# LSTM-with-residual kernel: partition-major x, h0 and output layout, recurrent-weight splitting moved from VectorE to ScalarE and GpSimd, input products spread earlier, unwaited increments dropped

A Trainium2 kernel in raw Bass, reviewed for correctness before it was run.

## The reference

~~~python
import numpy as np
import jax
import jax.numpy as jnp
def _softmax(x, axis=-1):
    return jax.nn.softmax(x, axis=axis)
def _gelu(x):
    return jax.nn.gelu(x, approximate=True)
def _silu(x):
    return jax.nn.silu(x)
def _sigmoid(x):
    return jax.nn.sigmoid(x)
def _layernorm(x, axis=-1, eps=1e-05):
    m = jnp.mean(x, axis=axis, keepdims=True)
    v = jnp.var(x, axis=axis, keepdims=True)
    return (x - m) / jnp.sqrt(v + eps)
def _scatter_add(tgt, idx, src, axis=0):
    return tgt.at[idx].add(src)
def _segment_sum(src, seg, n):
    return jax.ops.segment_sum(src, seg, n)
kernel_name = 'mk_cond_resid_d1_seqx_r4_c7ddbc'
def setup_inputs(seed: int=0):
    np.random.seed(seed)
    _w = jnp.asarray
    def _rec_inputs():
        import jax
        import jax.numpy as jnp
        _rk = jax.random.key(seed)
        x = -0.000125 + 0.9999 * jax.random.normal(jax.random.fold_in(_rk, 1), (2, 1024, 256), jnp.float32)
        _lenS = 1024 - jax.random.randint(jax.random.fold_in(_rk, 7), (2,), 0, max(1, 1024 // 4) + 1, jnp.int32)
        _lenS2 = 1024 - jax.random.randint(jax.random.fold_in(_rk, 8), (2,), 0, max(1, 1024 // 4) + 1, jnp.int32)
        cond_1024 = -0.00493535 + 1.00056 * jax.random.normal(jax.random.fold_in(_rk, 11), (2, 256), jnp.float32)
        return (x, cond_1024)
    x, cond_1024 = _rec_inputs()
    def _L0_cond_setup():
        import jax, jax.numpy as jnp
        import numpy as np
        N, T, D, H = (64, 128, 256, 256)
        def lstm_scan(x, h0, Wx, Wh, b):
            xW = jnp.einsum('ntd,dg->ntg', x, Wx) + b
            Hdim = h0.shape[1]
            c0 = jnp.zeros_like(h0)
            def step(carry, xw_t):
                prev_h, prev_c = carry
                a = xw_t + prev_h @ Wh
                i = jax.nn.sigmoid(a[:, :Hdim])
                f = jax.nn.sigmoid(a[:, Hdim:2 * Hdim])
                o = jax.nn.sigmoid(a[:, 2 * Hdim:3 * Hdim])
                g = jnp.tanh(a[:, 3 * Hdim:])
                next_c = f * prev_c + i * g
                next_h = o * jnp.tanh(next_c)
                return ((next_h, next_c), next_h)
            _, hs = jax.lax.scan(step, (h0, c0), jnp.swapaxes(xW, 0, 1))
            return jnp.swapaxes(hs, 0, 1)
        key = jax.random.key(seed)
        k1, k2, k3, k4 = jax.random.split(key, 4)
        x = jax.random.normal(k1, (N, T, D), dtype=jnp.float32)
        h0 = jax.random.normal(k2, (N, H), dtype=jnp.float32)
        Wx = jax.random.normal(k3, (D, 4 * H), dtype=jnp.float32) / np.sqrt(D)
        Wh = jax.random.normal(k4, (H, 4 * H), dtype=jnp.float32) / np.sqrt(H)
        b = jnp.zeros((4 * H,), dtype=jnp.float32)
        return {'x': x, 'h0': h0, 'Wx': Wx, 'Wh': Wh, 'b': b}
    _L0_cond_all = _L0_cond_setup()
    _L0_cond_in = {k: v for k, v in _L0_cond_all.items() if k in ('Wx', 'Wh', 'b')}
    del _L0_cond_all
    return {'x': x, 'cond_1024': cond_1024, 'L0_cond_Wx': _L0_cond_in['Wx'], 'L0_cond_Wh': _L0_cond_in['Wh'], 'L0_cond_b': _L0_cond_in['b']}
def reference(x, cond_1024, L0_cond_Wx, L0_cond_Wh, L0_cond_b):
    import jax
    import jax.numpy as jnp
    def _L0_cond_ref(x, h0, Wx, Wh, b):
        import jax, jax.numpy as jnp
        import numpy as np
        N, T, D, H = (64, 128, 256, 256)
        def lstm_scan(x, h0, Wx, Wh, b):
            xW = jnp.einsum('ntd,dg->ntg', x, Wx) + b
            Hdim = h0.shape[1]
            c0 = jnp.zeros_like(h0)
            def step(carry, xw_t):
                prev_h, prev_c = carry
                a = xw_t + prev_h @ Wh
                i = jax.nn.sigmoid(a[:, :Hdim])
                f = jax.nn.sigmoid(a[:, Hdim:2 * Hdim])
                o = jax.nn.sigmoid(a[:, 2 * Hdim:3 * Hdim])
                g = jnp.tanh(a[:, 3 * Hdim:])
                next_c = f * prev_c + i * g
                next_h = o * jnp.tanh(next_c)
                return ((next_h, next_c), next_h)
            _, hs = jax.lax.scan(step, (h0, c0), jnp.swapaxes(xW, 0, 1))
            return jnp.swapaxes(hs, 0, 1)
        return lstm_scan(x, h0, Wx, Wh, b)
    x = x + _L0_cond_ref(x, cond_1024, L0_cond_Wx, L0_cond_Wh, L0_cond_b)
    return x
_drawn_inputs = setup_inputs
def setup_inputs(seed=0):
    import zlib
    import numpy as np
    out = dict(_drawn_inputs(seed))
    spreads = {'L0_cond_b': (0.0, 0.1)}
    factors = {}
    for name, (base, spread) in spreads.items():
        noise = np.random.default_rng([zlib.crc32(name.encode()), seed]).standard_normal(out[name].shape)
        drawn = base * np.exp(spread * noise) if base else spread * noise
        out[name] = jnp.asarray(drawn.astype(out[name].dtype))
    for name, factor in factors.items():
        out[name] = (out[name] * factor).astype(out[name].dtype)
    return out
~~~

## The kernel before

This version passed the check below.

~~~python
from contextlib import ExitStack
import concourse.bass as bass
from concourse import mybir
F32 = mybir.dt.float32
F16 = mybir.dt.float16
BF16 = mybir.dt.bfloat16
I32 = mybir.dt.int32
ALU = mybir.AluOpType
ACT = mybir.ActivationFunctionType
AX = mybir.AxisListType
RMAX = bass.bass_isa.ReduceOp.max
P = 128
U = 16
AHEAD = 2
GATES = [2, 0, 1, 3]
O, I, F, G = range(4)
H_BITS = 14
W_TOP = 14
X_PARTS = 3
LEAST = 2.0 ** -46
def stores(groups):
    return [groups // 2, groups // 4, groups // 8, groups // 8 - 2, 2]
def lstm_residual(nc, x_t, h0_t, w_x, w_h, bias, out_t):
    D, T, B = x_t.shape
    H = h0_t.shape[0]
    KD, M = D // P, H // P
    C = M * 4
    R = T // U
    UB = U * B
    with ExitStack() as ctx:
        def sb(name, shape, dt=F32):
            return ctx.enter_context(nc.sbuf_tensor(name, shape, dt))
        def bank(name):
            return ctx.enter_context(nc.psum_tensor(name, [P, 512], F32))
        def sem(name):
            return ctx.enter_context(nc.semaphore(name))
        def sems(name):
            return [sem(f"{name}{m}") for m in range(M)]
        x_sb = sb("x_sb", [P, KD, T, B])
        wx_sb = sb("wx_sb", [P, KD, 4 * H])
        wh_sb = sb("wh_sb", [P, M, 4 * H])
        w_hi = sb("w_hi", [P, M, 4 * H], F16)
        w_lo = sb("w_lo", [P, M, 4 * H], F16)
        w_scaled = sb("w_scaled", [P, M, 4 * H])
        bias_sb = sb("bias_sb", [P, C])
        w_max = sb("w_max", [P, 1])
        w_top = sb("w_top", [P, 1])
        scale_w = sb("scale_w", [P, 1])
        scale_a = sb("scale_a", [P, 1])
        unscale = sb("unscale", [P, 1])
        xw_sb = sb("xw_sb", [P, R, C, U, X_PARTS, B], BF16)
        xw_whole = sb("xw_whole", [P, C, U, B])
        xw_left = sb("xw_left", [P, C, U, B])
        ident = sb("ident", [P, P], BF16)
        h0_sb = sb("h0_sb", [P, M, B])
        h_parts = sb("h_parts", [P, 2, M, 2, B], F16)
        h_ring = sb("h_ring", [P, U, M, B])
        acts = sb("acts", [P, 2, M, 5, B])
        o_gate = sb("o_gate", [P, 2, M, B])
        prods = sb("prods", [P, 2, M, 2, B])
        out_sb = sb("out_sb", [P, M, T, B])
        gate_ps = [[bank(f"gate_ps{p}{m}") for m in range(M)] for p in range(2)]
        chain_ps = [bank(f"chain_ps{m}") for m in range(M)]
        xw_ps = bank("xw_ps")
        sums = [chain_ps[m][:, 0:4 * B] for m in range(M)]
        cell = [chain_ps[m][:, 16:16 + B] for m in range(M)]
        tanh_c = [chain_ps[m][:, 32:32 + B] for m in range(M)]
        x_in = sem("x_in")
        x_rest_in = sem("x_rest_in")
        wx_in = sem("wx_in")
        bias_in = sem("bias_in")
        wh_in = sem("wh_in")
        h0_in = sem("h0_in")
        ident_made = sem("ident_made")
        w_max_done = sem("w_max_done")
        w_top_done = sem("w_top_done")
        scales_done = sem("scales_done")
        wx_halved = sem("wx_halved")
        bias_scaled = sem("bias_scaled")
        wh_halved = sem("wh_halved")
        w_cut = sem("w_cut")
        h0_scaled = sem("h0_scaled")
        cleared = sem("cleared")
        xw_done = sem("xw_done")
        xw_whole_done = sem("xw_whole_done")
        xw_part0_done = sem("xw_part0_done")
        xw_left_done = sem("xw_left_done")
        xw_part1_done = sem("xw_part1_done")
        xw_cut = sem("xw_cut")
        gates_done = sems("gates_done")
        sums_done = sems("sums_done")
        acts_done = sems("acts_done")
        prods_done = sems("prods_done")
        c_done = sems("c_done")
        c_kept = sems("c_kept")
        o_done = sems("o_done")
        tanh_c_done = sems("tanh_c_done")
        h_hi_done = sems("h_hi_done")
        h_done = sems("h_done")
        h_lo_done = sems("h_lo_done")
        out_done = sem("out_done")
        out_stored = sem("out_stored")
        block = ctx.enter_context(nc.Block())
        @block.sync
        def _(sp):
            x_v = x_t.rearrange("(k p) t b -> p k t b", p=P)
            first = AHEAD * U
            sp.dma_start(wh_sb[:], w_h.rearrange("(k p) n -> p k n", p=P)).then_inc(wh_in, 16)
            sp.dma_start(wx_sb[:], w_x.rearrange("(k p) n -> p k n", p=P)).then_inc(wx_in, 16)
            sp.dma_start(x_sb[:, :, 0:first], x_v[:, :, 0:first]).then_inc(x_in, 16)
            sp.dma_start(bias_sb[:], bias).then_inc(bias_in, 16)
            sp.dma_start(h0_sb[:], h0_t.rearrange("(m p) b -> p m b", p=P)).then_inc(h0_in, 16)
            sp.dma_start(x_sb[:, :, first:], x_v[:, :, first:]).then_inc(x_rest_in, 16)
            out_v = out_t.rearrange("(m p) t b -> p m t b", p=P)
            done = 0
            for n, groups in enumerate(stores(R)):
                sp.wait_ge(out_done, done + groups)
                ts = slice(done * U, (done + groups) * U)
                sp.dma_start(out_v[:, :, ts], out_sb[:, :, ts]).then_inc(out_stored, 16)
                done += groups
            sp.wait_ge(out_stored, 16 * (n + 1))
        @block.gpsimd
        def _(pool):
            pool.memset(ident[:], 0.0).then_inc(ident_made, 1)
            pool.wait_ge(ident_made, 1)
            pool.affine_select(out=ident[:], in_=ident[:], compare_op=ALU.not_equal, fill=1.0, base=0,
                               pattern=[[-1, P]], channel_multiplier=1).then_inc(ident_made, 1)
            pool.wait_ge(w_max_done, 1)
            pool.partition_all_reduce(w_top[:], w_max[:], P, RMAX).then_inc(w_top_done, 1)
        def w_tile(w, m, g, k):
            at = GATES[g] * H + m * P
            return w[:, k, at:at + P]
        def step_ps(p, m):
            return gate_ps[p][m][:, 0:4 * X_PARTS * B].rearrange("p (g s b) -> p g s b", g=4, s=X_PARTS)
        @block.tensor
        def _(pe):
            def put_inputs(p, r, u):
                for m in range(M):
                    pe.matmul(step_ps(p, m), ident[:], xw_sb[:, r, 4 * m:4 * m + 4, u],
                              start=True, stop=False, skip_group_check=True)
            def low_weights(p, k, m):
                h = h_parts[:, 1 - p, k, 0, :]
                for g in range(4):
                    pe.matmul(step_ps(p, m)[:, g, 0, :], w_tile(w_lo, m, g, k), h,
                              start=False, stop=False, skip_group_check=True)
            def high_weights(p, k, m):
                h = h_parts[:, 1 - p, k]
                for g in range(4):
                    mm = pe.matmul(step_ps(p, m)[:, g, 0:2], w_tile(w_hi, m, g, k), h,
                                   start=False, stop=(k == M - 1), skip_group_check=True)
                return mm
            def input_product(chunk, k, ts, n):
                m, g = divmod(chunk, 4)
                return pe.matmul(xw_ps[:, chunk * n * B:(chunk + 1) * n * B], w_tile(wx_sb, m, g, k),
                                 x_sb[:, k, ts, :], start=(k == 0), stop=(k == KD - 1))
            def step(r, u, inputs):
                p = (u + 1) % 2
                if u == U - 1:
                    pe.wait_ge(xw_cut, r + 2)
                put_inputs(p, r + (u + 1) // U, (u + 1) % U)
                if inputs:
                    if u == 0:
                        pe.wait_ge(xw_whole_done, r + AHEAD)
                    if u < C * KD:
                        mm = input_product(u // KD, u % KD, bass.ds((r + AHEAD) * U, U), U)
                    if u == min(C * KD, U) - 1:
                        mm.then_inc(xw_done, 1)
                pe.wait_ge(h_hi_done[0], r * U + u + 1)
                low_weights(p, 0, 0)
                low_weights(p, 0, 1)
                pe.wait_ge(h_hi_done[1], r * U + u + 1)
                low_weights(p, 1, 0)
                pe.wait_ge(h_lo_done[0], r * U + u + 1)
                high_weights(p, 0, 0)
                high_weights(p, 0, 1)
                pe.wait_ge(h_lo_done[1], r * U + u + 1)
                high_weights(p, 1, 0).then_inc(gates_done[0], 1)
                low_weights(p, 1, 1)
                high_weights(p, 1, 1).then_inc(gates_done[1], 1)
            pe.wait_ge(wx_halved, 1)
            pe.wait_ge(x_in, 16)
            for chunk in range(C):
                for k in range(KD):
                    mm = input_product(chunk, k, slice(0, AHEAD * U), AHEAD * U)
            mm.then_inc(xw_done, 1)
            pe.wait_ge(ident_made, 2)
            pe.wait_ge(xw_cut, 1)
            pe.wait_ge(h0_scaled, 1)
            pe.wait_ge(wh_halved, 1)
            put_inputs(0, 0, 0)
            for m in range(M):
                for g in range(4):
                    for k in range(M):
                        mm = pe.matmul(step_ps(0, m)[:, g, 0, :], w_tile(wh_sb, m, g, k), h0_sb[:, k, :],
                                       start=False, stop=(k == M - 1), skip_group_check=True)
                mm.then_inc(gates_done[m], 1)
            pe.wait_ge(w_cut, 3)
            pe.wait_ge(x_rest_in, 16)
            with pe.Fori(0, R - AHEAD) as r:
                for u in range(U):
                    step(r, u, True)
            for t in range((R - AHEAD) * U, T - 1):
                step(t // U, t % U, False)
        @block.scalar
        def _(act):
            act.preload_act_table(ACT.Tanh)
            act.wait_ge(scales_done, 2)
            unscale_reg = act.alloc_register("unscale_reg")
            act.load(unscale_reg, unscale[0:1, 0:1].bitcast(I32))
            def gates(p, m, t):
                act.wait_ge(sums_done[m], t + 1)
                act.activation(acts[:, p, m, 0:4, :], sums[m], ACT.Tanh, scale=unscale_reg)\
                   .then_inc(acts_done[m], 1)
            def out_gate(p, m, t):
                act.wait_ge(acts_done[m], t + 1)
                act.activation(o_gate[:, p, m], acts[:, p, m, O], ACT.Copy, scale=2.0 ** (H_BITS - 1),
                               bias=2.0 ** (H_BITS - 1)).then_inc(o_done[m], 1)
            def cell_tanh(p, m, t):
                act.wait_ge(c_done[m], t + 1)
                act.activation(tanh_c[m], cell[m], ACT.Tanh, scale=0.5).then_inc(tanh_c_done[m], 1)
            with act.Fori(0, R) as r:
                for u in range(U):
                    p, t = u % 2, r * U + u
                    gates(p, 0, t)
                    gates(p, 1, t)
                    out_gate(p, 0, t)
                    cell_tanh(p, 0, t)
                    out_gate(p, 1, t)
                    cell_tanh(p, 1, t)
        @block.vector
        def _(dve):
            dve.wait_ge(wh_in, 16)
            dve.tensor_reduce(w_max[:], wh_sb[:], AX.XY, ALU.max, apply_absolute_value=True)\
               .then_inc(w_max_done, 1)
            dve.wait_ge(wx_in, 16)
            dve.tensor_scalar(wx_sb[:, :, 0:3 * H], wx_sb[:, :, 0:3 * H], 0.5, None, ALU.mult)\
               .then_inc(wx_halved, 1)
            dve.memset(acts[:, 0, :, 4, :], 0.0).then_inc(cleared, 1)
            dve.wait_ge(w_max_done, 1)
            dve.tensor_scalar(wh_sb[:, :, 0:3 * H], wh_sb[:, :, 0:3 * H], 0.5, None, ALU.mult)\
               .then_inc(wh_halved, 1)
            dve.wait_ge(w_top_done, 1)
            top_bits = w_top[:].bitcast(I32)
            dve.tensor_scalar(top_bits, top_bits, 0x7F800000, None, ALU.bitwise_and).then_inc(w_top_done, 1)
            dve.wait_ge(w_top_done, 2)
            dve.tensor_scalar(w_top[:], w_top[:], LEAST, None, ALU.max).then_inc(w_top_done, 1)
            dve.wait_ge(w_top_done, 3)
            dve.tensor_scalar(scale_w[:].bitcast(I32), top_bits, -1.0, float((254 + W_TOP) << 23),
                              ALU.mult, ALU.add).then_inc(scales_done, 1)
            dve.tensor_scalar(unscale[:], w_top[:], 2.0 ** -(W_TOP + H_BITS), None, ALU.mult)\
               .then_inc(scales_done, 1)
            dve.wait_ge(scales_done, 2)
            dve.tensor_scalar(scale_a[:], scale_w[:], 2.0 ** H_BITS, None, ALU.mult).then_inc(scales_done, 1)
            dve.wait_ge(scales_done, 3)
            dve.wait_ge(h0_in, 16)
            dve.tensor_scalar(h0_sb[:], h0_sb[:], scale_a[:, 0:1], None, ALU.mult).then_inc(h0_scaled, 1)
            dve.wait_ge(bias_in, 16)
            bias_v = bias_sb[:].rearrange("p (m g) -> p m g", m=M)
            dve.tensor_scalar(bias_v[:, :, 0:3], bias_v[:, :, 0:3], 0.5, scale_a[:, 0:1], ALU.mult, ALU.mult)\
               .then_inc(bias_scaled, 1)
            dve.tensor_scalar(bias_v[:, :, 3:4], bias_v[:, :, 3:4], scale_a[:, 0:1], None, ALU.mult)\
               .then_inc(bias_scaled, 1)
            dve.wait_ge(bias_scaled, 2)
            def input_whole(ps, r):
                dve.scalar_tensor_tensor(out=xw_whole[:].rearrange("p c u b -> p c (u b)"), in0=ps,
                                         scalar=scale_a[:, 0:1],
                                         in1=bias_sb[:].unsqueeze(2).to_broadcast([P, C, UB]),
                                         op0=ALU.mult, op1=ALU.add).then_inc(xw_whole_done, 1)
            whole, left = (a[:].rearrange("p c u b -> p (c u) b") for a in (xw_whole, xw_left))
            def input_part(r, part):
                return xw_sb[:, r].rearrange("p c u s b -> p (c u) s b")[:, :, part]
            def cut_part0(r):
                dve.wait_ge(xw_whole_done, r + 1)
                dve.tensor_copy(input_part(r, 0), whole).then_inc(xw_part0_done, 1)
            def cut_left(r):
                dve.wait_ge(xw_part0_done, r + 1)
                dve.tensor_tensor(left, whole, input_part(r, 0), ALU.subtract).then_inc(xw_left_done, 1)
            def cut_part1(r):
                dve.wait_ge(xw_left_done, r + 1)
                dve.tensor_copy(input_part(r, 1), left).then_inc(xw_part1_done, 1)
            def cut_part2(r):
                dve.wait_ge(xw_part1_done, r + 1)
                dve.tensor_tensor(input_part(r, 2), left, input_part(r, 1), ALU.subtract).then_inc(xw_cut, 1)
            CUTS = [cut_part0, cut_left, cut_part1, cut_part2]
            dve.wait_ge(xw_done, 1)
            first_ps = xw_ps[:, 0:C * AHEAD * UB].rearrange("p (c a n) -> p c a n", c=C, a=AHEAD)
            input_whole(first_ps[:, :, 0], 0)
            for cut in CUTS:
                cut(0)
            dve.wait_ge(xw_cut, 1)
            input_whole(first_ps[:, :, 1], 1)
            dve.wait_ge(wh_halved, 1)
            dve.tensor_scalar(w_scaled[:], wh_sb[:], scale_w[:, 0:1], None, ALU.mult).then_inc(w_cut, 1)
            dve.tensor_scalar(w_hi[:], wh_sb[:], scale_w[:, 0:1], None, ALU.mult).then_inc(w_cut, 1)
            dve.wait_ge(w_cut, 2)
            dve.tensor_tensor(w_lo[:], w_scaled[:], w_hi[:], ALU.subtract).then_inc(w_cut, 1)
            dve.wait_ge(cleared, 1)
            dve.wait_ge(x_in, 16)
            dve.wait_ge(x_rest_in, 16)
            def add_parts(p, m, t):
                dve.wait_ge(gates_done[m], t + 1)
                dve.tensor_reduce(sums[m].rearrange("p (g b) -> p g b", b=B),
                                  step_ps(p, m).rearrange("p g s b -> p g b s"), AX.X, ALU.add)\
                   .then_inc(sums_done[m], 1)
            def products(p, m, t):
                dve.wait_ge(acts_done[m], t + 1)
                dve.scalar_tensor_tensor(out=prods[:, p, m], in0=acts[:, p, m, I:F + 1], scalar=1.0,
                                         in1=acts[:, p, m, G:G + 2], op0=ALU.add, op1=ALU.mult)\
                   .then_inc(prods_done[m], 1)
            def new_cell(p, m, t):
                dve.wait_ge(prods_done[m], t + 1)
                dve.scalar_tensor_tensor(out=cell[m], in0=prods[:, p, m, 1], scalar=0.5,
                                         in1=prods[:, p, m, 0], op0=ALU.mult, op1=ALU.add)\
                   .then_inc(c_done[m], 1)
            def keep_cell(p, m):
                dve.scalar_tensor_tensor(out=acts[:, 1 - p, m, 4], in0=prods[:, p, m, 1], scalar=0.5,
                                         in1=prods[:, p, m, 0], op0=ALU.mult, op1=ALU.add)\
                   .then_inc(c_kept[m], 1)
            def h_high(u, p, m, t):
                dve.wait_ge(tanh_c_done[m], t + 1)
                dve.tensor_tensor(h_parts[:, p, m, 0], o_gate[:, p, m], tanh_c[m], ALU.mult)\
                   .then_inc(h_hi_done[m], 1)
            def h_whole(u, p, m):
                dve.tensor_tensor(h_ring[:, u, m], o_gate[:, p, m], tanh_c[m], ALU.mult)\
                   .then_inc(h_done[m], 1)
            def h_low(u, p, m, t):
                dve.wait_ge(h_done[m], t + 1)
                dve.tensor_tensor(h_parts[:, p, m, 1], h_ring[:, u, m], h_parts[:, p, m, 0], ALU.subtract)\
                   .then_inc(h_lo_done[m], 1)
            def group(r, inputs, cut_next):
                for u in range(U):
                    p, t = u % 2, r * U + u
                    add_parts(p, 0, t)
                    add_parts(p, 1, t)
                    products(p, 0, t)
                    new_cell(p, 0, t)
                    products(p, 1, t)
                    keep_cell(p, 0)
                    new_cell(p, 1, t)
                    keep_cell(p, 1)
                    h_high(u, p, 0, t)
                    h_whole(u, p, 0)
                    h_high(u, p, 1, t)
                    h_low(u, p, 0, t)
                    h_whole(u, p, 1)
                    h_low(u, p, 1, t)
                    if cut_next and u % 2 and u // 2 < len(CUTS):
                        CUTS[u // 2](r + 1)
                    if inputs and u == U - 1:
                        dve.wait_ge(xw_done, r + 2)
                        input_whole(xw_ps[:, 0:C * UB].rearrange("p (c n) -> p c n", c=C), r + AHEAD)
                for m in range(M):
                    dve.wait_ge(h_done[m], t + 1)
                    ins = dve.scalar_tensor_tensor(out=out_sb[:, m, bass.ds(r * U, U)], in0=h_ring[:, :, m, :],
                                                   scalar=2.0 ** -H_BITS, in1=x_sb[:, m, bass.ds(r * U, U)],
                                                   op0=ALU.mult, op1=ALU.add)
                ins.then_inc(out_done, 1)
            with dve.Fori(0, R - AHEAD) as r:
                group(r, True, True)
            for r in range(R - AHEAD, R):
                group(r, False, r + 1 < R)
def kernel(**inputs):
    import numpy as np
    import concourse.bacc as bacc
    from concourse.bass_utils import run_bass_kernel_spmd
    x = np.asarray(inputs["x"])
    arrays = {
        "x_t": np.ascontiguousarray(x.transpose(2, 1, 0)),
        "h0_t": np.ascontiguousarray(np.asarray(inputs["cond_1024"]).T),
        "w_x": np.ascontiguousarray(inputs["L0_cond_Wx"]),
        "w_h": np.ascontiguousarray(inputs["L0_cond_Wh"]),
        "bias": np.ascontiguousarray(np.asarray(inputs["L0_cond_b"]).reshape(4, -1, P)[GATES]
                                     .transpose(2, 1, 0).reshape(P, -1)),
    }
    nc = bacc.Bacc("TRN2", target_bir_lowering=False, num_devices=1)
    args = [nc.dram_tensor(n, a.shape, F32, kind="ExternalInput").ap() for n, a in arrays.items()]
    out = nc.dram_tensor("out_t", arrays["x_t"].shape, F32, kind="ExternalOutput").ap()
    lstm_residual(nc, *args, out)
    r = run_bass_kernel_spmd(nc, [arrays], core_ids=[0])
    return np.ascontiguousarray(r.results[0]["out_t"].transpose(2, 1, 0))
~~~

## The change

The host now lays out x, h0 and the output partition-first. Loads and stores become contiguous runs per partition, and the residual add for a group of 16 steps becomes one flat instruction over both halves of the hidden state. Scaling `wh_sb` and splitting it into fp16 high and low parts leaves VectorE: ScalarE makes `w_scaled` and `w_hi`, and GpSimd makes `w_lo`. The sixteen input products of a group finish one step earlier, so VectorE can evacuate them at step 14 instead of 15. Increments that no instruction waits on (`c_kept`, `o_done`) are removed.

~~~diff
--- before.py
+++ after.py
@@ -19,12 +19,12 @@
 X_PARTS = 3
 LEAST = 2.0 ** -46
 def stores(groups):
     return [groups // 2, groups // 4, groups // 8, groups // 8 - 2, 2]
-def lstm_residual(nc, x_t, h0_t, w_x, w_h, bias, out_t):
-    D, T, B = x_t.shape
-    H = h0_t.shape[0]
-    KD, M = D // P, H // P
+def lstm_residual(nc, x_p, h0_p, w_x, w_h, bias, out_p):
+    _, T, KD, B = x_p.shape
+    M = h0_p.shape[1]
+    H = M * P
     C = M * 4
     R = T // U
     UB = U * B
     with ExitStack() as ctx:
@@ -35,9 +35,9 @@
         def sem(name):
             return ctx.enter_context(nc.semaphore(name))
         def sems(name):
             return [sem(f"{name}{m}") for m in range(M)]
-        x_sb = sb("x_sb", [P, KD, T, B])
+        x_sb = sb("x_sb", [P, T, KD, B])
         wx_sb = sb("wx_sb", [P, KD, 4 * H])
         wh_sb = sb("wh_sb", [P, M, 4 * H])
         w_hi = sb("w_hi", [P, M, 4 * H], F16)
         w_lo = sb("w_lo", [P, M, 4 * H], F16)
@@ -57,9 +57,9 @@
         h_ring = sb("h_ring", [P, U, M, B])
         acts = sb("acts", [P, 2, M, 5, B])
         o_gate = sb("o_gate", [P, 2, M, B])
         prods = sb("prods", [P, 2, M, 2, B])
-        out_sb = sb("out_sb", [P, M, T, B])
+        out_sb = sb("out_sb", [P, T, M, B])
         gate_ps = [[bank(f"gate_ps{p}{m}") for m in range(M)] for p in range(2)]
         chain_ps = [bank(f"chain_ps{m}") for m in range(M)]
         xw_ps = bank("xw_ps")
         sums = [chain_ps[m][:, 0:4 * B] for m in range(M)]
@@ -77,9 +77,10 @@
         scales_done = sem("scales_done")
         wx_halved = sem("wx_halved")
         bias_scaled = sem("bias_scaled")
         wh_halved = sem("wh_halved")
-        w_cut = sem("w_cut")
+        w_hi_done = sem("w_hi_done")
+        w_lo_done = sem("w_lo_done")
         h0_scaled = sem("h0_scaled")
         cleared = sem("cleared")
         xw_done = sem("xw_done")
         xw_whole_done = sem("xw_whole_done")
@@ -91,10 +92,8 @@
         sums_done = sems("sums_done")
         acts_done = sems("acts_done")
         prods_done = sems("prods_done")
         c_done = sems("c_done")
-        c_kept = sems("c_kept")
-        o_done = sems("o_done")
         tanh_c_done = sems("tanh_c_done")
         h_hi_done = sems("h_hi_done")
         h_done = sems("h_done")
         h_lo_done = sems("h_lo_done")
@@ -102,22 +101,20 @@
         out_stored = sem("out_stored")
         block = ctx.enter_context(nc.Block())
         @block.sync
         def _(sp):
-            x_v = x_t.rearrange("(k p) t b -> p k t b", p=P)
             first = AHEAD * U
             sp.dma_start(wh_sb[:], w_h.rearrange("(k p) n -> p k n", p=P)).then_inc(wh_in, 16)
             sp.dma_start(wx_sb[:], w_x.rearrange("(k p) n -> p k n", p=P)).then_inc(wx_in, 16)
-            sp.dma_start(x_sb[:, :, 0:first], x_v[:, :, 0:first]).then_inc(x_in, 16)
+            sp.dma_start(x_sb[:, 0:first], x_p[:, 0:first]).then_inc(x_in, 16)
             sp.dma_start(bias_sb[:], bias).then_inc(bias_in, 16)
-            sp.dma_start(h0_sb[:], h0_t.rearrange("(m p) b -> p m b", p=P)).then_inc(h0_in, 16)
-            sp.dma_start(x_sb[:, :, first:], x_v[:, :, first:]).then_inc(x_rest_in, 16)
-            out_v = out_t.rearrange("(m p) t b -> p m t b", p=P)
+            sp.dma_start(h0_sb[:], h0_p).then_inc(h0_in, 16)
+            sp.dma_start(x_sb[:, first:], x_p[:, first:]).then_inc(x_rest_in, 16)
             done = 0
             for n, groups in enumerate(stores(R)):
                 sp.wait_ge(out_done, done + groups)
                 ts = slice(done * U, (done + groups) * U)
-                sp.dma_start(out_v[:, :, ts], out_sb[:, :, ts]).then_inc(out_stored, 16)
+                sp.dma_start(out_p[:, ts], out_sb[:, ts]).then_inc(out_stored, 16)
                 done += groups
             sp.wait_ge(out_stored, 16 * (n + 1))
         @block.gpsimd
         def _(pool):
@@ -126,8 +123,10 @@
             pool.affine_select(out=ident[:], in_=ident[:], compare_op=ALU.not_equal, fill=1.0, base=0,
                                pattern=[[-1, P]], channel_multiplier=1).then_inc(ident_made, 1)
             pool.wait_ge(w_max_done, 1)
             pool.partition_all_reduce(w_top[:], w_max[:], P, RMAX).then_inc(w_top_done, 1)
+            pool.wait_ge(w_hi_done, 2)
+            pool.tensor_tensor(w_lo[:], w_scaled[:], w_hi[:], ALU.subtract).then_inc(w_lo_done, 1)
         def w_tile(w, m, g, k):
             at = GATES[g] * H + m * P
             return w[:, k, at:at + P]
         def step_ps(p, m):
@@ -151,21 +150,22 @@
                 return mm
             def input_product(chunk, k, ts, n):
                 m, g = divmod(chunk, 4)
                 return pe.matmul(xw_ps[:, chunk * n * B:(chunk + 1) * n * B], w_tile(wx_sb, m, g, k),
-                                 x_sb[:, k, ts, :], start=(k == 0), stop=(k == KD - 1))
+                                 x_sb[:, ts, k, :], start=(k == 0), stop=(k == KD - 1))
             def step(r, u, inputs):
                 p = (u + 1) % 2
                 if u == U - 1:
                     pe.wait_ge(xw_cut, r + 2)
                 put_inputs(p, r + (u + 1) // U, (u + 1) % U)
                 if inputs:
                     if u == 0:
                         pe.wait_ge(xw_whole_done, r + AHEAD)
-                    if u < C * KD:
-                        mm = input_product(u // KD, u % KD, bass.ds((r + AHEAD) * U, U), U)
-                    if u == min(C * KD, U) - 1:
-                        mm.then_inc(xw_done, 1)
+                    for i in range(C * KD):
+                        if i * (U - 1) // (C * KD) == u:
+                            mm = input_product(i // KD, i % KD, bass.ds((r + AHEAD) * U, U), U)
+                            if i == C * KD - 1:
+                                mm.then_inc(xw_done, 1)
                 pe.wait_ge(h_hi_done[0], r * U + u + 1)
                 low_weights(p, 0, 0)
                 low_weights(p, 0, 1)
                 pe.wait_ge(h_hi_done[1], r * U + u + 1)
@@ -193,9 +193,9 @@
                     for k in range(M):
                         mm = pe.matmul(step_ps(0, m)[:, g, 0, :], w_tile(wh_sb, m, g, k), h0_sb[:, k, :],
                                        start=False, stop=(k == M - 1), skip_group_check=True)
                 mm.then_inc(gates_done[m], 1)
-            pe.wait_ge(w_cut, 3)
+            pe.wait_ge(w_lo_done, 1)
             pe.wait_ge(x_rest_in, 16)
             with pe.Fori(0, R - AHEAD) as r:
                 for u in range(U):
                     step(r, u, True)
@@ -203,9 +203,12 @@
                 step(t // U, t % U, False)
         @block.scalar
         def _(act):
             act.preload_act_table(ACT.Tanh)
+            act.wait_ge(wh_halved, 1)
             act.wait_ge(scales_done, 2)
+            act.activation(w_scaled[:], wh_sb[:], ACT.Copy, scale=scale_w[:, 0:1]).then_inc(w_hi_done, 1)
+            act.activation(w_hi[:], wh_sb[:], ACT.Copy, scale=scale_w[:, 0:1]).then_inc(w_hi_done, 1)
             unscale_reg = act.alloc_register("unscale_reg")
             act.load(unscale_reg, unscale[0:1, 0:1].bitcast(I32))
             def gates(p, m, t):
                 act.wait_ge(sums_done[m], t + 1)
@@ -213,9 +216,9 @@
                    .then_inc(acts_done[m], 1)
             def out_gate(p, m, t):
                 act.wait_ge(acts_done[m], t + 1)
                 act.activation(o_gate[:, p, m], acts[:, p, m, O], ACT.Copy, scale=2.0 ** (H_BITS - 1),
-                               bias=2.0 ** (H_BITS - 1)).then_inc(o_done[m], 1)
+                               bias=2.0 ** (H_BITS - 1))
             def cell_tanh(p, m, t):
                 act.wait_ge(c_done[m], t + 1)
                 act.activation(tanh_c[m], cell[m], ACT.Tanh, scale=0.5).then_inc(tanh_c_done[m], 1)
             with act.Fori(0, R) as r:
@@ -288,13 +291,8 @@
             for cut in CUTS:
                 cut(0)
             dve.wait_ge(xw_cut, 1)
             input_whole(first_ps[:, :, 1], 1)
-            dve.wait_ge(wh_halved, 1)
-            dve.tensor_scalar(w_scaled[:], wh_sb[:], scale_w[:, 0:1], None, ALU.mult).then_inc(w_cut, 1)
-            dve.tensor_scalar(w_hi[:], wh_sb[:], scale_w[:, 0:1], None, ALU.mult).then_inc(w_cut, 1)
-            dve.wait_ge(w_cut, 2)
-            dve.tensor_tensor(w_lo[:], w_scaled[:], w_hi[:], ALU.subtract).then_inc(w_cut, 1)
             dve.wait_ge(cleared, 1)
             dve.wait_ge(x_in, 16)
             dve.wait_ge(x_rest_in, 16)
             def add_parts(p, m, t):
@@ -313,10 +311,9 @@
                                          in1=prods[:, p, m, 0], op0=ALU.mult, op1=ALU.add)\
                    .then_inc(c_done[m], 1)
             def keep_cell(p, m):
                 dve.scalar_tensor_tensor(out=acts[:, 1 - p, m, 4], in0=prods[:, p, m, 1], scalar=0.5,
-                                         in1=prods[:, p, m, 0], op0=ALU.mult, op1=ALU.add)\
-                   .then_inc(c_kept[m], 1)
+                                         in1=prods[:, p, m, 0], op0=ALU.mult, op1=ALU.add)
             def h_high(u, p, m, t):
                 dve.wait_ge(tanh_c_done[m], t + 1)
                 dve.tensor_tensor(h_parts[:, p, m, 0], o_gate[:, p, m], tanh_c[m], ALU.mult)\
                    .then_inc(h_hi_done[m], 1)
@@ -345,17 +342,17 @@
                     h_whole(u, p, 1)
                     h_low(u, p, 1, t)
                     if cut_next and u % 2 and u // 2 < len(CUTS):
                         CUTS[u // 2](r + 1)
-                    if inputs and u == U - 1:
+                    if inputs and u == U - 2:
                         dve.wait_ge(xw_done, r + 2)
                         input_whole(xw_ps[:, 0:C * UB].rearrange("p (c n) -> p c n", c=C), r + AHEAD)
-                for m in range(M):
-                    dve.wait_ge(h_done[m], t + 1)
-                    ins = dve.scalar_tensor_tensor(out=out_sb[:, m, bass.ds(r * U, U)], in0=h_ring[:, :, m, :],
-                                                   scalar=2.0 ** -H_BITS, in1=x_sb[:, m, bass.ds(r * U, U)],
-                                                   op0=ALU.mult, op1=ALU.add)
-                ins.then_inc(out_done, 1)
+                dve.wait_ge(h_done[M - 1], t + 1)
+                dve.scalar_tensor_tensor(out=out_sb[:, bass.ds(r * U, U)].rearrange("p t m b -> p (t m b)"),
+                                         in0=h_ring[:].rearrange("p u m b -> p (u m b)"),
+                                         scalar=2.0 ** -H_BITS,
+                                         in1=x_sb[:, bass.ds(r * U, U)].rearrange("p t m b -> p (t m b)"),
+                                         op0=ALU.mult, op1=ALU.add).then_inc(out_done, 1)
             with dve.Fori(0, R - AHEAD) as r:
                 group(r, True, True)
             for r in range(R - AHEAD, R):
                 group(r, False, r + 1 < R)
@@ -363,18 +360,19 @@
     import numpy as np
     import concourse.bacc as bacc
     from concourse.bass_utils import run_bass_kernel_spmd
     x = np.asarray(inputs["x"])
+    B, T, D = x.shape
     arrays = {
-        "x_t": np.ascontiguousarray(x.transpose(2, 1, 0)),
-        "h0_t": np.ascontiguousarray(np.asarray(inputs["cond_1024"]).T),
+        "x_p": np.ascontiguousarray(x.reshape(B, T, -1, P).transpose(3, 1, 2, 0)),
+        "h0_p": np.ascontiguousarray(np.asarray(inputs["cond_1024"]).reshape(B, -1, P).transpose(2, 1, 0)),
         "w_x": np.ascontiguousarray(inputs["L0_cond_Wx"]),
         "w_h": np.ascontiguousarray(inputs["L0_cond_Wh"]),
         "bias": np.ascontiguousarray(np.asarray(inputs["L0_cond_b"]).reshape(4, -1, P)[GATES]
                                      .transpose(2, 1, 0).reshape(P, -1)),
     }
     nc = bacc.Bacc("TRN2", target_bir_lowering=False, num_devices=1)
     args = [nc.dram_tensor(n, a.shape, F32, kind="ExternalInput").ap() for n, a in arrays.items()]
-    out = nc.dram_tensor("out_t", arrays["x_t"].shape, F32, kind="ExternalOutput").ap()
+    out = nc.dram_tensor("out_p", arrays["x_p"].shape, F32, kind="ExternalOutput").ap()
     lstm_residual(nc, *args, out)
     r = run_bass_kernel_spmd(nc, [arrays], core_ids=[0])
-    return np.ascontiguousarray(r.results[0]["out_t"].transpose(2, 1, 0))
+    return np.ascontiguousarray(r.results[0]["out_p"].transpose(3, 1, 2, 0)).reshape(B, T, D)
~~~

## The check

The check is the build for the chip, then a run in the instruction-level simulator with its race detector on. The run must end, and the outputs must be finite and agree with the reference within bounds. The ways it can end:

A. it passes
B. a data race: two accesses to the same memory (SBUF, PSUM or DRAM) that nothing orders, a PSUM bank conflict among them
C. a semaphore race: a wait that different increments can meet, or an increment or clear that is not ordered with a wait and can change what the wait sees
D. deadlock or hang: instructions wait on each other for ever, whether the build finds the cycle, the simulator stops, or the run times out
E. NaN or inf turns up in an output or on the way
F. wrong values: finite, but they differ from the reference by more than the check allows
G. a read of memory that was never written or still holds another tile's data, or an access out of bounds
H. the build refuses the kernel: no space, an operand or instruction that the hardware rules do not allow, or a check of the builder such as low-precision accumulation
I. the chip stops the program with an error

## The review, before the run

Sizes: B=2, T=1024, KD=M=2, C=8, U=16, R=64, AHEAD=2.

**Weight split across three engines.**
- ScalarE reads `wh_sb` after `act.wait_ge(wh_halved, 1)`. VectorE raised that semaphore after its own wait on `wh_in`, so the unhalved last quarter is covered too.
- `scale_w` and `unscale` are covered by `act.wait_ge(scales_done, 2)`.
- GpSimd waits `w_hi_done` at 2, and both increments come from ScalarE in order. PE waits `w_lo_done` at 1, which carries `w_hi` transitively.
- There is no cycle. GpSimd finishes `partition_all_reduce` before the new wait, and nothing in the scale chain needs `w_lo`.
- `scale_w` is a power of two, so `w_scaled` is exact. `w_lo` takes up whatever rounding `w_hi` received. The scaled maximum stays below 2^15, inside fp16.
- `ACT.Copy` with a `[P,1]` scale, and a GpSimd `tensor_tensor` with fp32 and fp16 inputs, are new forms here. The Trainium skill's ScalarE page allows a per-partition scale operand. All GpSimd operands are in SBUF.

**Input products.** `i * 15 // 16` maps i=0,1 to u=0 and i=2..15 to u=1..14. All sixteen are issued in order, with k=0 before k=1 for each chunk. `xw_done` rises once per group, at u=14, to r+2.
- VectorE waits for r+2 at the end of u=14. PE issues that product before its wait on h of step 14, so there is no deadlock.
- PE reuses `xw_ps` at u=0 after `xw_whole_done >= r+2`. The two prologue calls give 2, and group r raises it to r+3, which is what group r+1 needs.
- A `start` clears only written-bits in the bank, so finished chunks keep their data.

**`xw_whole` reuse.** It is overwritten at u=14. Its last reader is `cut_left` at u=3, and `cut_part1` at u=5 waits on that. `cut_part0(r+1)` in group r sees the value written in group r-1. PE's `xw_cut >= r+2` at u=15 is met by `cut_part2` at u=7.

**Dropped increments.** Nothing waited on `c_kept` or `o_done`, so no ordering edge disappears.
- `o_gate` is ordered by the following `cell_tanh` on ScalarE, through `tanh_c_done[m]`.
- `keep_cell` is ordered before the next `products` through `add_parts`, `sums_done`, `gates` and `acts_done`.
- Both rest on in-order completion within an engine. The earlier version already relied on that: its m=0 write of `out_sb` carried no increment and was covered by m=1's `out_done`.

**Residual instruction.** It waits only `h_done[M - 1]`. `h_low(u, p, 0, t)` has already waited `h_done[0] >= t+1`, and `h_whole` for m=0 precedes m=1 on the same engine. `h_ring` is next written at the following group's u=0, after a round trip through ScalarE.

**Layouts.**
- `x.reshape(B,T,-1,P).transpose(3,1,2,0)` gives [P,T,KD,B] with feature k·128+p, matching the weights' `(k p)` split. h0 and the inverse transform of the output agree.
- The flattening `(t m b)` has strides 4, 2, 1 and merges. Rearranging an access with a runtime index is already done for `xw_sb[:, r]`.
- `x_sb[:, ts, k, :]` is [P,n,2] with step 4: 64 columns in the prologue, 32 in the loop. The earlier version also gave a three-dimensional moving operand against a flat output.
- The last runtime slice ends at 63·16+16 = 1024.

**DMA.** The two x loads write disjoint row ranges. PE waits `x_in` before the prologue and `x_rest_in` before the loop. Stores of 32, 16, 8, 6 and 2 groups sum to 64.

**PSUM.** `chain_ps` accesses by ScalarE and VectorE keep their semaphore chain. The new GpSimd work stays in SBUF.

**Least trusted:** the operand forms of the moved instructions, `act.activation(w_hi[:], wh_sb[:], ACT.Copy, scale=scale_w[:, 0:1])` and the GpSimd subtract with mixed dtypes. The race detector's view of instructions without increments comes next.

Chances: A 88%, B 4%, C 1%, D 1%, E 0.5%, F 2%, G 0.5%, H 2.5%, I 0.5%.

Forecast: A.

## The result

The version passed the check.

## Why

The pass agrees with tracing each changed hand-off. Slips named below were not run.

**Weight split.** ScalarE reads `wh_sb` after `act.wait_ge(wh_halved, 1)`, and VectorE does not write `wh_sb` after that increment. `act.wait_ge(scales_done, 2)` covers `scale_w` and `unscale`, because the third increment comes only after VectorE itself waits for two. GpSimd waits `pool.wait_ge(w_hi_done, 2)`, so both `w_scaled` and `w_hi` exist. PE's `pe.wait_ge(w_lo_done, 1)` then covers `w_lo` directly and `w_hi` through GpSimd's wait. A GpSimd wait of 1 would have ordered `w_scaled` but not `w_hi`. A PE wait on `w_hi_done` would have left `w_lo` unordered.

**Numbers of the split.** `scale_w` is a power of two, so `w_scaled` is exact and stays below 2^15. `w_lo` is formed from the `w_hi` actually stored, so moving the rounding of `w_hi` to another engine changes only how a weight divides between the two parts, apart from `w_lo`'s own fp16 rounding, which moved to GpSimd.

**Input products.** `i * (U - 1) // (C * KD)` puts i=0 and 1 at u=0 and i=15 at u=14. All sixteen are issued, and `xw_done` reaches r+2 in group r. VectorE waits for that value at the end of u=14. PE issues the last product in its own step 14, before that step's wait on `h_hi_done[0]`. PE's step 13 needs only the h values that VectorE produced at u=13. Moving VectorE's wait to the end of u=13 would only stall. At the end of u=12 it would deadlock, because PE's step 13 waits on h that VectorE has not yet computed.

**Reuse of `xw_ps` and `xw_whole`.** PE waits `pe.wait_ge(xw_whole_done, r + AHEAD)` at u=0, before i=0 and i=1. The two prologue calls give 2, and group r raises the count to r+3. `xw_whole` is rewritten at u=14, while its readers `cut_part0` and `cut_left` run at u=1 and u=3.

**Dropped increments.** No line waits on `c_kept` or `o_done` in the earlier version, so no ordering is lost. `o_gate` is followed on ScalarE by `cell_tanh`, whose `tanh_c_done` VectorE awaits. `keep_cell` is followed by the next `add_parts`, `sums_done`, `gates` and `acts_done`, which `products` awaits. The earlier version, which passed, already leaned on in-order completion: its m=0 write of `out_sb` had no increment of its own.

**Residual.** `out_sb`, `x_sb` and `h_ring` all flatten in the order step, half, batch. `h_low` has already waited on both `h_done` semaphores before the flat instruction, so the shorter wait loses nothing. A `h_ring` left in another axis order would have added the wrong h to x with every size still matching.

**Host layout.** Feature k·128+p goes to partition p, slot k, which matches the `(k p)` load of the weights. The final transpose and reshape invert it.

The evidence is one pass. It does not show how close the values came to the bounds, nor which of these edges the race detector used. That the build accepts the two moved operand forms is known only from the pass.

## On a chip

The check compiled the kernel for the chip but ran it only in the simulator, so chip timing is untested. The Trainium skill's VectorE page warns that consecutive VectorE instructions without a semaphore can read stale data; the code puts several instructions and a ScalarE round trip between `keep_cell` and the `products` that reads it. No chip run is shown.

## The review in hindsight

The forecast of a pass was right. What decided it was tracing each deleted increment to a surviving chain, then observing that the earlier passing version "already relied on that" with its m=0 write of `out_sb`. Counting `xw_done` and `xw_whole_done` through the prologue and one group closed the moved evacuation.

Two weaknesses are real. The review named the operand forms of the moved instructions as the least trusted place, whose refusal by the build would be H, yet gave H 2.5% and B 4%. It also settled the deadlock question for the chosen step only. It did not work out that waiting one step earlier would stall and two steps earlier would lock up, which shows how much margin the placement has.

## What to carry to other kernels

When increments are deleted as unused, search for every wait on them, then name the later semaphore that still carries each write to its reader, and check that the two instructions complete in order, which DMAs from one engine need not do. When a producer and a consumer move to different steps of a software pipeline, recount the semaphore from the prologue on, and check that the producer needs nothing the consumer makes after its wait. When work moves to another engine, list every buffer it reads and find a wait for each on the new engine.
